# A change to a kernel

A Trainium2 kernel in raw Bass. Each change is traced through the code before it is run; then its result is given, and at the end why.

## The inputs

From the reference program:

~~~python
kernel_name = 'mk_xattn_ffn_d2_seqx_r8_369f1e'
~~~

The reference program's inputs, by name, type and shape:

~~~text
x: float32 [32, 64, 128]
ctx_1024: float32 [32, 64, 128]
mask_Bx1x1xS2_ff0: float32 [32, 1, 1, 64]
L0_xattn_w_q: float32 [128, 128]
L0_xattn_b_q: float32 [128]
L0_xattn_w_k: float32 [128, 128]
L0_xattn_b_k: float32 [128]
L0_xattn_w_v: float32 [128, 128]
L0_xattn_b_v: float32 [128]
L0_xattn_w_o: float32 [128, 128]
L0_xattn_b_o: float32 [128]
L0_ffn_shared_gate: float32 [128, 352]
L0_ffn_shared_up: float32 [128, 352]
L0_ffn_shared_down: float32 [352, 128]
L0_ffn_routed_gate: float32 [7, 128, 352]
L0_ffn_routed_up: float32 [7, 128, 352]
L0_ffn_routed_down: float32 [7, 352, 128]
L0_ffn_Wr: float32 [128, 7]
L0_ffn_routing_bias: float32 [7]
L1_xattn_tgt_bias: float32 [1, 1, 64, 64]
L1_xattn_src_wq: float32 [128, 128]
L1_xattn_src_bq: float32 [128]
L1_xattn_src_wk: float32 [128, 128]
L1_xattn_src_bk: float32 [128]
L1_xattn_src_wv: float32 [128, 128]
L1_xattn_src_bv: float32 [128]
L1_xattn_src_wo: float32 [128, 128]
L1_xattn_src_bo: float32 [128]
L1_xattn_tgt_wq: float32 [128, 128]
L1_xattn_tgt_bq: float32 [128]
L1_xattn_tgt_wk: float32 [128, 128]
L1_xattn_tgt_bk: float32 [128]
L1_xattn_tgt_wv: float32 [128, 128]
L1_xattn_tgt_bv: float32 [128]
L1_xattn_tgt_wo: float32 [128, 128]
L1_xattn_tgt_bo: float32 [128]
L1_xattn_lstm_w: float32 [384, 512]
L1_xattn_lstm_b: float32 [512]
L1_xattn_ffn_w1: float32 [128, 512]
L1_xattn_ffn_b1: float32 [512]
L1_xattn_ffn_w2: float32 [512, 128]
L1_xattn_ffn_b2: float32 [128]
L1_ffn_wg: float32 [128, 8]
L1_ffn_w1: float32 [8, 128, 512]
L1_ffn_b1: float32 [8, 512]
L1_ffn_w2: float32 [8, 512, 128]
L1_ffn_b2: float32 [8, 128]
~~~

## The kernel

This version passes the check below. Parts that the changes do not touch are left out, as marked.

~~~python
from contextlib import ExitStack
import concourse.bass as bass
import numpy as np
from concourse import mybir
F32 = mybir.dt.float32
U32 = mybir.dt.uint32
I32 = mybir.dt.int32
F32R = mybir.dt.float32r
ALU = mybir.AluOpType
ACT = mybir.ActivationFunctionType
AX = mybir.AxisListType
P = 128
D = 128
B, S = 32, 64
T = B * S
NT = T // P
H, DK = 16, 8
RG = 4
HR = H // RG
NC = H // 2
E0, HID = 8, 352
NR = E0 - 1
CH = [(0, 128), (128, 128), (256, 96)]
QUAD = 4
NCH = E0 * HID // P
CHUNKS = [(4 * f + e, c) for f in range(E0 // QUAD) for e in range(QUAD) for c in range(3 if e < QUAD - 1 else 2)]
LAST = {e: max(a for a, (x, _) in enumerate(CHUNKS) if x == e) for e in range(E0)}
E1, DFF = 8, 512
NF = DFF // P
CAP = int(1.25 * T / E1)
SL = [(0, 128), (128, 128), (256, 64)]
NSLOT = E1 * CAP
DR = D + 2
NOWHERE = 65536.0
QSCALE = float(DK) ** -0.5
EPS = 1e-5
GRP = T // 512
BURST = 20
WARM_LSTM = 1
BLK = 4
NBLK = S // BLK
NU0, NU1 = NT, 2 * NT
GROUPS = [(0, 4), (4, 8), (8, 11), (11, NT)]
ADDED_AT = [4 * hi + 7 for _, hi in GROUPS[:3]]
C_BQ, C_BK, C_BV = [0, 3, 6], [1, 4, 7], [2, 5, 8]
C_BO1, C_BO2 = 9, 10
C_LB, C_F1, C_B1 = 11, 15, 19
N_COLS = C_B1 + E1 * NF
def wait(eng, sem, value):
    if isinstance(value, int) and value <= 0:
        return
    eng.wait_ge(sem, value)
def steps(eng, n, step):
    step(0, 0)
    step(1, 1)
    if n > 4:
        with eng.Fori(1, n // 2 - 1) as g:
            step(2 * g, 0)
            step(2 * g + 1, 1)
    step(n - 2, 0)
    step(n - 1, 1)
def steps4(eng, n, step):
    for j in range(4):
        step(j, j)
    with eng.Fori(1, n // 4 - 1) as g:
        for j in range(4):
            step(4 * g + j, j)
    for j in range(4):
        step(n - 4 + j, j)
def steps_of_tiles(eng, step):
    def four(g):
        for j in range(4):
            step(4 * g + j, j, 2 * g + j // 2)
    four(0)
    with eng.Fori(1, NU1 // 4 - 1) as g:
        four(g)
    four(NU1 // 4 - 1)
def known(v, *values):
    return isinstance(v, int) and v in values
def build(nc, io, out):
    with ExitStack() as ctx:
        def sb(name, shape, dt=F32):
            return ctx.enter_context(nc.sbuf_tensor(name, shape, dt))
        def psum(name, shape):
            return ctx.enter_context(nc.psum_tensor(name, shape, F32))
        def sem(name):
            return ctx.enter_context(nc.semaphore(name))
        slots_in = nc.dram_tensor("slots_in", (NSLOT, DR), F32, kind="Internal").ap()
        x_mid = nc.dram_tensor("x_mid", (T, D), F32, kind="Internal").ap()
        X = sb("X", [P, NT, D])
# ... lines 91 to 96 left out
        XN = big[:, 4096:4096 + NT * DR].rearrange("p (i d) -> p i d", i=NT)
        G = [big[:, i * 512:i * 512 + 512].rearrange("p (t g b) -> p t g b", t=BLK, g=4) for i in range(2)]
# ... lines 99 to 116 left out
        sc = [sb(f"sc{i}", [P, H, S]) for i in range(2)]
        mx = [sb(f"mx{i}", [P, H]) for i in range(2)]
        PTs = [sb(f"PTs{i}", [P, NC, P]) for i in range(2)]
        rs = [sb(f"rs{i}", [P, H]) for i in range(2)]
        on = [sb(f"on{i}", [P, H, DK]) for i in range(2)]
        oT = [sb(f"oT{i}", [P, P]) for i in range(2)]
        xo = [sb(f"xo{i}", [P, D]) for i in range(2)]
        wat = sb("wat", [P, 12, D])
# ... lines 125 to 137 left out
        ident = sb("ident", [P, P])
# ... lines 139 to 142 left out
        before = small[:, 0:NR * NR]
# ... lines 144 to 161 left out
        with ExitStack() as parts_only:
            def part(name, n):
                return parts_only.enter_context(nc.sbuf_tensor(name, [P, n], F32R))
# ... lines 165 to 169 left out
        earlier = sb("earlier", [P, P])
# ... lines 171 to 177 left out
        SC = psum("SC", [P, RG, 512])
        PJ = psum("PJ", [P, 512])
        PT = psum("PT", [P, 2, 512])
        MI = psum("MI", [P, 512])
        TPB = [MI, PJ]
# ... lines 183 to 200 left out
        N_CONST, N_ATTN, N_MOE, N_LATE = 10, 1, 5, 8
        block = ctx.enter_context(nc.Block())
        @block.sync
        def _(sp):
            sp.dma_start(X[:, :, :], io["x"].rearrange("(i p) d -> p i d", p=P)).then_inc(s["x_loaded"], 16)
            for dst, src in ((ident, "ident"), (cols, "cols"), (hm, "hm"), (small, "small"), (rows, "rows"),
                             (rb, "rb"), (sooner, "sooner"), (wr, "wr"), (wg1, "wg1"), (token, "token")):
                sp.dma_start(dst[:].rearrange("p a b -> p (a b)") if len(dst.shape) == 3 else dst[:, :],
                             io[src]).then_inc(s["consts_loaded"], 16)
            sp.dma_start(wat[:, :, :], io["wat"]).then_inc(s["attn_w_loaded"], 16)
            def ctx_tile(i, p):
                sp.dma_start(kvs[p][:, :, :, :].rearrange("p b r s -> p (b r s)"), io["ctxT"][:, bass.ds(2 * i * P, 2 * P)]).then_inc(kv_loaded[p], 16)
            def load0(n, p):
                wait(sp, s["proj_done"], n - 1)
                ctx_tile(n, p)
            load0(0, 0)
# ... lines 217 to 234 left out
            def ctx_again(i):
                wait(sp, s["proj_done"], NU0 + 2 * i - 1)
                ctx_tile(i, 0)
            def expert_weights(e):
                sp.dma_start(w1s[:, bass.ds(e, 1), :].rearrange("p a f -> p (a f)"),
                             io["e1w1"][bass.ds(e * P, P), :]).then_inc(s["expert_w_loaded"], 16)
                sp.dma_start(w2s[:, bass.ds(e, 1), :, :].rearrange("p a c d -> p (a c) d"),
                             io["e1w2"][bass.ds(e * DFF, DFF), :].rearrange("(c p) d -> p c d", p=P)
                             ).then_inc(s["expert_w_loaded"], 16)
# ... lines 244 to 274 left out
        def _(pool):
            k = [0]
            def link(ins):
                k[0] += 1
                ins.then_inc(s["prep_step"], 1)
                pool.wait_ge(s["prep_step"], k[0])
# ... lines 281 to 290 left out
            def scaled(ap, factor):
                link(pool.tensor_scalar(ap, ap, factor, None, ALU.mult))
# ... lines 293 to 304 left out
            def resid(n, p):
                pool.wait_ge(s["xo_ready"], n + 1)
                xt = X[:, bass.ds(n, 1), :].rearrange("p a d -> p (a d)")
                pool.tensor_tensor(xt, xo[p][:, :], xt, ALU.add).then_inc(s["resid_done"], 1)
            def resid2(e, _):
                for u, (w, parts) in enumerate(((wg, wgP), (wu, wuP))):
                    resid(2 * e + u, u)
                    src, hi, lo = w[:, bass.ds(e, 1), :].rearrange("p a k -> p (a k)"), *(
                        part[:, bass.ds(e * HID, HID)] for part in parts)
                    pool.tensor_copy(hi, src).then_inc(s["w_rounded"], 1)
                    pool.wait_ge(s["w_rounded"], 2 * e + u + 1)
                    pool.tensor_tensor(lo, src, hi, ALU.subtract).then_inc(s["w_split"], 1)
            pool.sem_inc(s["resid_done"], 2)
# ... lines 318 to 329 left out
            def kv_copy(i):
                pool.wait_ge(s["proj_done"], NU0 + 2 * i)
                pool.tensor_copy(kvs[1][:, :, :, :], xnT[:, bass.ds(i * P, P)].rearrange("p (b s) -> p b s", b=2).unsqueeze(2)
                                 .broadcast_to([P, 2, 2, S])).then_inc(s["kv_copied"], 1)
            def tile(i, more):
                if more:
                    kv_copy(i + 1)
                pool.tensor_copy(xtm.rearrange("p (t b) -> p b t", b=B)[:, bass.ds(2 * i, 2), :],
                                 xnT[:, bass.ds(i * P, P)].rearrange("p (b t) -> p b t", b=2)).then_inc(s["xtm_copied"], 1)
            kv_copy(0)
            with pool.Fori(0, NT - 1) as i:
                tile(i, True)
            tile(NT - 1, False)
            pool.wait_ge(s["x_mid_loaded"], 64)
# ... lines 344 to 363 left out
        def _(pe):
            pe.wait_ge(s["consts_loaded"], 16 * N_CONST)
            def ln_pass(r, w_logits):
                def logits(q):
                    pe.wait_ge(s["ln_evacuated"], r * GRP + q + 1)
                    wait(pe, s["logits_copied"], (r // 2) * GRP + q - 1)
                    for t in range(4):
                        i = 4 * q + t
                        last = pe.matmul(SC[:, q % 2, 8 * t:8 * t + 8], xnT[:, i * P:i * P + P], w_logits,
                                         start=True, stop=True)
                    last.then_inc(s["logits_done"], 1)
                for q in range(GRP):
                    pe.wait_ge(s["ln_xn"], r * GRP + q + 1)
                    wait(pe, s["ln_evacuated"], r * GRP + q - 1)
                    for t in range(4):
                        last = pe.transpose(TPB[q % 2][:, t * P:t * P + P], xn[q % 2][:, t, :], ident[:, :])
                    last.then_inc(s["ln_transposed"], 1)
                    if w_logits is not None and q:
                        logits(q - 1)
                if w_logits is not None:
                    logits(GRP - 1)
            def proj(a, n, i, p):
                if a == 0 or a == 1:
                    cnt = (NU0 // 2 + i + 1) if a == 1 else None
                    if a == 1:
                        pe.wait_ge(kv_loaded[0], 16 * cnt)
                    elif isinstance(n, int):
                        pe.wait_ge(kv_loaded[p], 16 * (n // 2 + 1))
                    else:
                        pe.wait_ge(kv_loaded[p], 8 * (n - p) + 16)
                else:
                    pe.wait_ge(s["kv_copied"], i + 1)
                wait(pe, s["kexp_ready"], n)
                xt = xnT[:, bass.ds(i * P, P)]
                pe.matmul(PJ[:, 0:P], wat[:, 4 * a, :], xt, start=True, stop=True)
                pe.matmul(PJ[:, P:2 * P], wat[:, 4 * a + 1, :], kvs[p][:, :, 0, :], start=True, stop=True)
                for b in range(2):
                    last = pe.matmul(PJ[:, (2 + b) * P:(3 + b) * P], kvs[p][:, b, :, :].rearrange("p r s -> p (r s)"),
                                     wat[:, 4 * a + 2, :], start=True, stop=True)
                last.then_inc(s["proj_done"], 1)
            def keep_warm(bank, n):
                for _ in range(n):
                    pe.matmul(bank, warm[:, 0:P], warm[:, :], start=True, stop=True)
            def scores(n, p, read_sem, read_count):
                pe.wait_ge(s["q_ready"], n + 1)
                pe.wait_ge(s["kexp_ready"], n + 1)
                wait(pe, s[read_sem], read_count)
                for r in range(RG):
                    for b in range(2):
                        last = pe.matmul(SC[S * b:S * b + S, r, 0:HR * S], qT[p][32 * r:32 * r + 32, S * b:S * b + S],
                                         kexp[p][32 * r:32 * r + 32, :, S * b:S * b + S], start=True, stop=True)
                last.then_inc(s["scores_done"], 1)
            def probs_t(n, p):
                wait(pe, s["pt_copied"], n)
                pe.wait_ge(s["exp_done"], n + 1)
                for c in range(NC):
                    last = pe.transpose(PT[:, c // 4, (c % 4) * P:(c % 4) * P + P],
                                        sc[p][:, 2 * c:2 * c + 2, :], ident[:, :])
                last.then_inc(s["pt_done"], 1)
            def pv(n, p, v):
                pe.wait_ge(s["pt_copied"], n + 1)
                pe.wait_ge(s["v_copied"], n + 1)
                for c in range(NC):
                    for b in range(2):
                        last = pe.matmul(MI[S * b:S * b + S, 18 * c:18 * c + 18], PTs[p][:, c, S * b:S * b + S],
                                         vblk[v][:, c, b, :, :], start=True, stop=True)
                last.then_inc(s["pv_done"], 1)
            def out_t(n, p):
                pe.wait_ge(s["norm_done"], n + 1)
                pe.transpose(MI[:, 0:P], on[p][:, :, :], ident[:, :]).then_inc(s["ot_done"], 1)
            ln_pass(0, None)
            pe.wait_ge(s["attn_w_loaded"], 16 * N_ATTN)
            pe.wait_ge(s["prep_done"], 1)
            pe.wait_ge(s["ln_evacuated"], GRP)
            def out0(n, p):
                pe.wait_ge(s["ot_copied"], n + 1)
                pe.matmul(MI[:, 0:P], oT[p][:, :], wat[:, 3, :], start=True, stop=True).then_inc(s["wo_done"], 1)
            def step0(n, v):
                p = v % 2
                if not known(n, NU0 - 2, NU0 - 1):
                    proj(0, n + 2, n + 2, p)
                if not known(n, 0, 1):
                    out_t(n - 2, p)
                if not known(n, 0):
                    probs_t(n - 1, 1 - p)
                if not known(n, 0, 1):
                    out0(n - 2, p)
                if not known(n, NU0 - 1):
                    scores(n + 1, 1 - p, "soft_done", n + 1)
                if not known(n, 0):
                    wait(pe, s["xo_ready"], n - 1)
                    pv(n - 1, 1 - p, (v - 1) % 4)
            proj(0, 0, 0, 0)
            scores(0, 0, "soft_done", 0)
            proj(0, 1, 1, 1)
            steps4(pe, NU0, step0)
            out_t(NU0 - 2, 0)
            probs_t(NU0 - 1, 1)
            out0(NU0 - 2, 0)
            pe.wait_ge(s["xo_ready"], NU0 - 1)
            pv(NU0 - 1, 1, (NU0 - 1) % 4)
            out_t(NU0 - 1, 1)
            out0(NU0 - 1, 1)
            ln_pass(1, wr[:, :])
            pe.wait_ge(s["ln_evacuated"], 2 * GRP)
            pe.wait_ge(s["moe0_w_loaded"], 16 * N_MOE)
            pe.wait_ge(s["logits_copied"], GRP)
            keep_warm(SC[:, 3, :], BURST)
            pe.wait_ge(s["w_split"], 2 * E0)
            pe.wait_ge(s["x_split"], GRP)
            with pe.Fori(0, GRP) as q:
                xq = [part[:, bass.ds(q * 512, 512)] for part in xP]
                def product(bank, parts, o):
                    pairs = ((0, 0), (0, 1), (1, 0))
                    for j, (a, b) in enumerate(pairs):
                        last = pe.matmul(bank, parts[a][:, o:o + P], xq[b], start=(j == 0), stop=(j == 2))
                    return last
                def down(e):
                    pe.wait_ge(s["h_done"], q * NCH + LAST[e] + 1)
                    pe.wait_ge(s["acc_done"], q * E0 + e + 1)
                    for t in range(4):
                        for c, (_, w) in enumerate(CH):
                            h = hD[e // QUAD] if e % QUAD == QUAD - 1 and c == 2 else hT[e % 2][:, c, :]
                            last = pe.matmul(PT[:, e % 2, t * P:t * P + P], h[0:w, t * P:t * P + P],
                                             wd[0:w, e, c, :], start=(c == 0), stop=(c == 2))
                    last.then_inc(s["down_done"], 1)
# ... lines 490 to 499 left out
            for u in range(2):
                pe.matmul(SC[:, u, :], wat[:, 7 + 4 * u, :], lw[:, 1, :], start=True, stop=True)
            for g in range(4):
                last = pe.matmul(SC[:, 2, g:g + 1], lw[:, 1, g * P:g * P + P], cols[:, C_BO1:C_BO1 + 1],
                                 start=True, stop=True)
            last.then_inc(s["fold_done"], 1)
            ln_pass(2, None)
            def step1(m, v, i):
                n, p = NU0 + m, v % 2
                if not known(m, NU1 - 2, NU1 - 1):
                    proj(1 + p, n + 2, i + 1, p)
                if not known(m, 0, 1):
                    out_t(n - 2, p)
                if not known(m, 0):
                    probs_t(n - 1, 1 - p)
                if not known(m, NU1 - 1):
                    scores(n + 1, 1 - p, "biased_done", m + 1)
                if not known(m, 0):
                    pe.wait_ge(s["ot_copied"], n - 1)
                    pv(n - 1, 1 - p, (v - 1) % 4)
            pe.wait_ge(s["ln_evacuated"], 3 * GRP)
            pe.wait_ge(s["fold_copied"], 1)
            pe.wait_ge(s["l_bias_ready"], 1)
            proj(1, NU0, 0, 0)
            scores(NU0, 0, "biased_done", 0)
            proj(2, NU0 + 1, 0, 1)
            steps_of_tiles(pe, step1)
            NA = NU0 + NU1
            out_t(NA - 2, 0)
            probs_t(NA - 1, 1)
            pe.wait_ge(s["ot_copied"], NA - 1)
            pv(NA - 1, 1, 3)
            out_t(NA - 1, 1)
            OG = [MI, PJ]
            def gate_in(k, g):
                m = BLK * k + g
                wait(pe, s["g_copied"], m if m > BLK else m - 1)
                dst = SC[:, 2 + g % 2 if k == 0 else 2, 0:P]
                pe.matmul(dst, lw[:, 0, g * P:g * P + P], xtm[:, k * P:k * P + P], start=True, stop=False)
                pe.matmul(dst, lwo[:, 0, g * P:g * P + P], otm[0][:, k * P:k * P + P], start=False, stop=False)
                pe.matmul(dst, lwo[:, 1, g * P:g * P + P], otm[1][:, k * P:k * P + P], start=False, stop=True
                          ).then_inc(s["g_done"], 1)
            def preload(kp, j, copied):
                u = j % 2
                pe.wait_ge(s["g_copied"], copied)
                pe.matmul(SC[:, u, 0:3 * B], ident[:, :], G[kp][:, j, 0:3, :], start=True, stop=False)
                pe.matmul(OG[u][:, 0:B], ident[:, :], G[kp][:, j, 3, :], start=True, stop=False)
            def ffn_in(i, c, bank):
                pe.matmul(bank, f1[:, c * P:c * P + P], Hall[:, 4 * i:4 * i + 4, :], start=True, stop=True
                          ).then_inc(s["f_done"], 1)
            def ffn_out(i, c, bank):
                pe.wait_ge(s["relu_done"], 4 * i + c + 1)
                last = pe.matmul(bank, F1T[i % 2][:, c, :], f2[:, c, :], start=(c == 0), stop=(c == 3))
                if c == 3:
                    last.then_inc(s["f2_done"], 1)
            def rows_t(a, lo, hi):
                pe.wait_ge(s["ln_xn"], 3 * GRP + a + 1)
                wait(pe, s["rows_copied"], a)
                for i in range(lo, hi):
                    bank = PT[:, 1, (i - lo) * P:(i - lo) * P + P] if i - lo < 4 else PJ[:, 0:P]
                    last = pe.transpose(bank, XN[:, i, 0:D], ident[:, :])
                last.then_inc(s["rows_transposed"], 1)
            def rows_logits(a, lo, hi, bank):
                pe.wait_ge(s["rows_evacuated"], a + 1)
                for i in range(lo, hi):
                    o = 8 * (i - GROUPS[a][0])
                    last = pe.matmul(bank[:, o:o + 8], xnT[:, i * P:i * P + P], wg1[:, :], start=True, stop=True)
                if hi == GROUPS[a][1]:
                    last.then_inc(s["rows_logits"], 1)
            def lstm_step(k, kp, j, more):
# ... lines 570 to 575 left out
                last.then_inc(s["gates_done"], 1)
                pe.matmul(OG[u][:, 0:B], lw[:, 2, 3 * P:4 * P], h_old, start=False, stop=True
                          ).then_inc(s["o_gate_done"], 1)
                if j < BLK - 1:
# ... lines 580 to 586 left out
                for a in range(3):
# ... lines 588 to 590 left out
                    elif t == ADDED_AT[a] + 12:
                        rows_logits(a, lo, min(lo + 3, hi), PT[:, 1, :])
                    elif t == ADDED_AT[a] + 13 and hi - lo > 3:
                        rows_logits(a, lo + 3, hi, PT[:, 1, :])
                if k >= 2:
                    if j == 0:
                        wait(pe, s["f_added"], k - 2)
                    ffn_out(k - 2, j, PT[:, 0, 0:P])
                if k >= 1:
                    wait(pe, s["relu_done"], 4 * (k - 1) + j)
                    ffn_in(k - 1, j, SC[:, 3, 0:P])
                else:
                    keep_warm(PT[:, 0, :], WARM_LSTM)
            def lstm_pair(g, more):
                for kp in range(2):
                    for j in range(BLK):
                        lstm_step(2 * g + kp, kp, j, more - kp)
            keep_warm(SC[:, 2, :], BURST)
            pe.wait_ge(s["biased_done"], NU1)
            pe.wait_ge(s["xtm_copied"], NT)
            pe.wait_ge(s["ot_copied"], NA)
            for g in range(BLK):
                gate_in(0, g)
            gate_in(1, 0)
            pe.wait_ge(s["pt_copied"], NA)
            preload(0, 0, BLK)
            for g in range(NBLK // 2):
                lstm_pair(g, 3 if g < NBLK // 2 - 1 else 1)
            pe.wait_ge(s["h_ready"], S + 1)
            pe.wait_ge(s["o_done"], S)
            for c in range(4):
                if c == 3:
                    pe.wait_ge(s["relu_done"], 4 * (NT - 1))
                ffn_in(NT - 1, c, SC[:, c, 0:P])
            pe.wait_ge(s["f_added"], NT - 2)
            for c in range(4):
                ffn_out(NT - 2, c, PT[:, 0, 0:P])
            for c in range(4):
                ffn_out(NT - 1, c, MI[:, 0:P])
            rows_t(3, 11, NT)
            pe.wait_ge(s["last_evacuated"], 1)
            rows_logits(3, 11, NT, SC[:, 0, :])
            pe.wait_ge(s["onehot_ready"], 1)
            hot = r3[:, :, :].rearrange("p i e -> p (i e)")
            pe.matmul(PT[:, 0, 0:P], earlier[:, :], hot, start=True, stop=True)
            pe.matmul(PJ[:, 0:P], sooner[:, :], hot, start=True, stop=True)
            pe.matmul(MI[:, 0:P], same_b[:, :], hot, start=True, stop=True).then_inc(s["count_done"], 1)
            def expert_in(e, p):
                pe.wait_ge(xin_loaded[e], 32)
                wait(pe, s["xin_copied"], e - 1)
                for c, (o, w) in enumerate(SL):
                    last = pe.transpose(PT[:, p, o:o + w], xin[e][0:w, c, 0:D], ident[0:w, 0:w])
                last.then_inc(s["xin_transposed"], 1)
            def expert_mid(e, p):
                pe.wait_ge(s["xin_copied"], e + 1)
                for c in range(NF):
                    if c % 2 == 0:
                        wait(pe, s["e1_relu_a"], 2 * e - 1 + c // 2)
                    else:
                        wait(pe, s["e1_relu_v"], 2 * e - 1 + c // 2)
                    pe.matmul(SC[:, c, 0:CAP], w1s[:, e, c * P:c * P + P], xsT[p][:, :], start=True, stop=True
                              ).then_inc(s["e1_done"], 1)
            def expert_out(e, p):
                pe.wait_ge(s["e1_relu_a"], 2 * e + 2)
                pe.wait_ge(s["e1_relu_v"], 2 * e + 2)
                wait(pe, s["y_biased"], e - 1)
                for t, (o, w) in enumerate(SL):
                    for c in range(NF):
                        last = pe.matmul(TPB[p][0:w, t * P:t * P + P], hE[p][:, c, o:o + w], w2s[:, e, c, :],
                                         start=(c == 0), stop=(c == NF - 1))
                last.then_inc(s["e2_done"], 1)
            def expert(e, p):
                expert_mid(e, p)
                if not (isinstance(e, int) and e == E1 - 1):
                    expert_in(e + 1, 1 - p)
                expert_out(e, p)
# ... lines 667 to 674 left out
        def _(act):
            act.wait_ge(s["prep_done"], 1)
            def ln_pass(r):
                for q in range(GRP):
                    act.wait_ge(s["ln_transposed"], r * GRP + q + 1)
                    if r == 1:
                        act.activation(xP[0][:, q * 512:q * 512 + 512], TPB[q % 2][:, :], ACT.Copy)
                    act.activation(xnT[:, q * 512:q * 512 + 512], TPB[q % 2][:, :], ACT.Copy
                                   ).then_inc(s["ln_evacuated"], 1)
            def q_copy(a, n, p):
                act.wait_ge(s["proj_done"], n + 1)
                act.activation(qT[p][:, :], PJ[:, 0:P], ACT.Identity, bias=cols[:, C_BQ[a]:C_BQ[a] + 1],
                               scale=QSCALE).then_inc(s["q_ready"], 1)
            def v_copy(n, v):
                wait(act, s["pv_done"], n - 3)
                for h in range(2):
                    src = PJ[64 * h:64 * h + 64, 2 * P:4 * P].rearrange("p (b c h d) -> p c b h d", b=2, c=NC, h=2)
                    last = act.activation(vblk[v][64 * h:64 * h + 64, :, :, h, 0:DK], src[:, :, :, h, :], ACT.Copy)
                last.then_inc(s["v_copied"], 1)
            def exp(n, p):
                act.wait_ge(s["soft_done"], n + 1)
                act.activation(sc[p][:, :, :], sc[p][:, :, :], ACT.Exp).then_inc(s["exp_done"], 1)
            def pt_copy(n, p):
                act.wait_ge(s["pt_done"], n + 1)
                for h in range(2):
                    last = act.activation(PTs[p][:, 4 * h:4 * h + 4, :], PT[:, h, :].rearrange("p (c t) -> p c t", c=4),
                                          ACT.Copy)
                last.then_inc(s["pt_copied"], 1)
            def ot_copy(a, n, p):
                act.wait_ge(s["ot_done"], n + 1)
                act.activation(oT[p][:, :], MI[:, 0:P], ACT.Identity, bias=cols[:, C_BV[a]:C_BV[a] + 1]
                               ).then_inc(s["ot_copied"], 1)
            def otm_copy(n, u, i):
                act.wait_ge(s["ot_done"], n + 1)
                act.activation(otm[u].rearrange("p (t b) -> p b t", b=B)[:, bass.ds(2 * i, 2), :],
                               MI[:, 0:P].rearrange("p (b t) -> p b t", b=2), ACT.Identity,
                               bias=cols[:, C_BV[1 + u]:C_BV[1 + u] + 1]).then_inc(s["ot_copied"], 1)
            ln_pass(0)
            def xo_copy(n, p):
                act.wait_ge(s["wo_done"], n + 1)
                act.wait_ge(s["resid_done"], n + 1)
                act.activation(xo[p][:, :], MI[:, 0:P], ACT.Copy).then_inc(s["xo_ready"], 1)
            def step0(n, v):
                p = v % 2
                if not known(n, 0, 1):
                    ot_copy(0, n - 2, p)
                if not known(n, NU0 - 2, NU0 - 1):
                    q_copy(0, n + 2, p)
                    v_copy(n + 2, (v + 2) % 4)
                if not known(n, 0):
                    pt_copy(n - 1, 1 - p)
                if not known(n, 0, 1):
                    xo_copy(n - 2, p)
                exp(n, p)
            for n in range(2):
                q_copy(0, n, n)
                v_copy(n, n)
            steps4(act, NU0, step0)
            ot_copy(0, NU0 - 2, 0)
            pt_copy(NU0 - 1, 1)
            xo_copy(NU0 - 2, 0)
            ot_copy(0, NU0 - 1, 1)
            xo_copy(NU0 - 1, 1)
            ln_pass(1)
            act.wait_ge(s["route_step"], 1)
            act.activation(r1[:, :, 0:NR], r1[:, :, 0:NR], ACT.Exp, scale=-1.0).then_inc(s["sig_ready"], 1)
            with act.Fori(0, GRP) as q:
                for a in range(NCH):
                    act.wait_ge(s["gu_done"], q * NCH + a + 1)
                    act.activation(sg[a % 2], SC[:, a % 2, :], ACT.Silu).then_inc(s["silu_done"], 1)
            act.wait_ge(s["fold_done"], 1)
            for u in range(2):
                last = act.activation(lwo[:, u, :], SC[:, u, :], ACT.Copy)
            last.then_inc(s["fold_copied"], 1)
            ln_pass(2)
            def step1(m, v, i):
                n, p = NU0 + m, v % 2
                if not known(m, 0, 1):
                    otm_copy(n - 2, p, i - 1)
                if not known(m, NU1 - 2, NU1 - 1):
                    q_copy(1 + p, n + 2, p)
                    v_copy(n + 2, (v + 2) % 4)
                if not known(m, 0):
                    pt_copy(n - 1, 1 - p)
                exp(n, p)
            for u in range(2):
# ... lines 761 to 763 left out
            otm_copy(NU0 + NU1 - 2, 0, NT - 1)
            pt_copy(NU0 + NU1 - 1, 1)
            otm_copy(NU0 + NU1 - 1, 1, NT - 1)
            def g_copy(k, kp, g):
                act.wait_ge(s["g_done"], BLK * k + g + 1)
                act.activation(G[kp][:, :, g, :], SC[:, 2 + g % 2 if k == 0 else 2, 0:P].rearrange("p (t b) -> p t b", t=BLK), ACT.Identity,
                               bias=l_bias[:, g:g + 1]).then_inc(s["g_copied"], 1)
            def relu(i, c, bank):
                act.wait_ge(s["f_done"], 4 * i + c + 1)
                act.activation(F1T[i % 2][:, c, :], bank, ACT.Relu, bias=cols[:, C_F1 + c:C_F1 + c + 1]
                               ).then_inc(s["relu_done"], 1)
            def lstm_pair(g, more):
                for kp in range(2):
                    for j in range(BLK):
                        k = 2 * g + kp
                        t, u = BLK * k + j, j % 2
                        act.wait_ge(s["gates_done"], t + 1)
                        act.activation(th[u][:, 0:3, :], SC[:, u, 0:3 * B].rearrange("p (g b) -> p g b", g=3), ACT.Tanh
                                       ).then_inc(s["tanh_done"], 1)
                        act.wait_ge(s["o_gate_done"], t + 1)
                        act.activation(th[u][:, 3, :], [MI, PJ][u][:, 0:B], ACT.Tanh).then_inc(s["o_done"], 1)
                        if t >= 5:
                            relu((t - 5) // 4, (t - 5) % 4, SC[:, 3, 0:P])
                        act.wait_ge(s["c_done"], t + 1)
                        act.activation(tc[u][:, :], c2[u][:, :], ACT.Tanh, scale=0.5).then_inc(s["tc_done"], 1)
                        if j < BLK - 1 and more - kp > 0:
                            g_copy(k + 1, 1 - kp, j + 1)
                        elif j == BLK - 1 and more - kp > 1:
                            g_copy(k + 2, kp, 0)
# ... lines 793 to 800 left out
            act.wait_ge(s["rows_transposed"], 4)
            act.activation(xnT[:, 11 * P:15 * P], PT[:, 1, :], ACT.Copy).then_inc(s["rows_evacuated"], 1)
            act.wait_ge(s["gate_step"], 2)
            act.activation(r1[:, :, :], r1[:, :, :], ACT.Exp).then_inc(s["gexp_ready"], 1)
            def xin_copy(e, p):
                act.wait_ge(s["xin_transposed"], e + 1)
                act.activation(xsT[p][:, :], PT[:, p, 0:CAP], ACT.Copy).then_inc(s["xin_copied"], 1)
            def expert(e, p):
                wait(act, s["e2_done"], e - 1)
                for c in (0, 2):
                    act.wait_ge(s["e1_done"], NF * e + c + 1)
                    act.activation(hE[p][:, c, :], SC[:, c, 0:CAP], ACT.Relu,
                                   bias=cols[:, bass.ds(C_B1 + NF * e + c, 1)]).then_inc(s["e1_relu_a"], 1)
                if not (isinstance(e, int) and e == E1 - 1):
                    xin_copy(e + 1, 1 - p)
            def y_scale(e, p):
                act.wait_ge(s["y_biased"], e + 1)
                for c, (_, w) in enumerate(SL):
                    last = act.activation(yo[p][0:w, c, :], yo[p][0:w, c, :], ACT.Copy, scale=xin[e][0:w, c, D:D + 1])
                last.then_inc(s["y_ready"], 1)
            xin_copy(0, 0)
# ... lines 822 to 827 left out
        def _(dve):
            dve.wait_ge(s["x_loaded"], 16)
            newton = [0]
            def link(ins):
                newton[0] += 1
                ins.then_inc(s["ln_newton"], 1)
                dve.wait_ge(s["ln_newton"], newton[0])
            def moments(a, b):
                link(dve.tensor_tensor(mean[:, a:b], st[:, a:b, 1], st[:, a:b, 4], ALU.add))
                link(dve.tensor_scalar(mean[:, a:b], mean[:, a:b], 0.5, None, ALU.mult))
                link(dve.tensor_tensor(nw[:, a:b], st[:, a:b, 1], st[:, a:b, 4], ALU.subtract))
                link(dve.scalar_tensor_tensor(nw[:, a:b], nw[:, a:b], 0.25, nw[:, a:b], ALU.mult, ALU.mult))
            def variance(a, b):
                link(dve.tensor_tensor(var[:, a:b], st[:, a:b, 2], st[:, a:b, 5], ALU.add))
                link(dve.scalar_tensor_tensor(var[:, a:b], var[:, a:b], 1.0 / D, nw[:, a:b], ALU.mult, ALU.add))
                link(dve.tensor_scalar(var[:, a:b], var[:, a:b], EPS, None, ALU.add))
            def first_guess(a, b):
                link(dve.tensor_scalar(guess[:, a:b], var[:, a:b].bitcast(I32), 1, None, ALU.logical_shift_right))
                link(dve.tensor_scalar(rstd[:, a:b].bitcast(I32), guess[:, a:b], -1.0, float(0x5F3759DF), ALU.mult,
                                       ALU.add))
            def refine(a, b):
                link(dve.scalar_tensor_tensor(nw[:, a:b], rstd[:, a:b], -0.5, rstd[:, a:b], ALU.mult, ALU.mult))
                link(dve.tensor_tensor(nw[:, a:b], nw[:, a:b], var[:, a:b], ALU.mult))
                link(dve.scalar_tensor_tensor(rstd[:, a:b], nw[:, a:b], 1.5, rstd[:, a:b], ALU.add, ALU.mult))
            def rsqrt(a, b):
                moments(a, b)
                variance(a, b)
                first_guess(a, b)
                for _ in range(3):
                    refine(a, b)
            def ln_pass(r, copy_logits):
                def stats(i, p):
                    dve.bn_stats(st[:, bass.ds(i, 1), :].rearrange("p a d -> p (a d)"),
                                 X[:, bass.ds(i, 1), :].rearrange("p a d -> p (a d)")).then_inc(s["ln_stats"], 1)
                steps(dve, NT, stats)
                dve.wait_ge(s["ln_stats"], (r + 1) * NT)
                rsqrt(0, NT)
                def logits(q):
                    dve.wait_ge(s["logits_done"], (r // 2) * GRP + q + 1)
                    dve.tensor_copy(lg[:, 4 * q:4 * q + 4, :],
                                    SC[:, q % 2, 0:32].rearrange("p (i e) -> p i e", i=4)
                                    ).then_inc(s["logits_copied"], 1)
                for q in range(GRP):
                    wait(dve, s["ln_transposed"], r * GRP + q - 1)
                    for t in range(4):
                        i = 4 * q + t
                        last = dve.tensor_scalar(xn[q % 2][:, t, :], X[:, i, :], mean[:, i:i + 1], rstd[:, i:i + 1],
                                                 ALU.subtract, ALU.mult)
                    last.then_inc(s["ln_xn"], 1)
                    if copy_logits and q > 1:
                        logits(q - 2)
                if copy_logits:
                    logits(GRP - 2)
                    logits(GRP - 1)
            def front(a, n, p):
                dve.wait_ge(s["q_ready"], n + 1)
                dve.wait_ge(s["v_copied"], n + 1)
                wait(dve, s["scores_done"], n - 1)
                k_in = PJ[:, P:2 * P].unsqueeze(1).broadcast_to([P, HR, P])
                alone = hm[:, :].unsqueeze(2).broadcast_to([P, HR, P])
                dve.scalar_tensor_tensor(kexp[p][:, :, :], k_in, cols[:, C_BK[a]:C_BK[a] + 1], alone, ALU.add, ALU.mult
                ).then_inc(s["kexp_ready"], 1)
            def soft(a, n, p, bias, between):
                dve.wait_ge(s["scores_done"], n + 1)
                ps = SC[:, :, 0:HR * S].rearrange("p r (j k) -> p r j k", j=HR)
                t = sc[p][:, :, :]
                t4 = t.rearrange("p (r j) k -> p r j k", r=RG)
                if a == 0:
                    dve.tensor_reduce(mx[p][:, :].rearrange("p (r j) -> p r j", r=RG), ps, AX.X, ALU.max
                                      ).then_inc(s["max_done"], 1)
                    between()
                    wait(dve, s["pt_done"], n - 1)
                    dve.wait_ge(s["max_done"], n + 1)
                    dve.tensor_tensor(t4, ps, mx[p][:, :].rearrange("p (r j) -> p r j", r=RG).unsqueeze(3).broadcast_to(
                        [P, RG, HR, S]), ALU.subtract).then_inc(s["soft_done"], 1)
                else:
                    wait(dve, s["pt_done"], n - 1)
                    dve.tensor_tensor(t4, ps, bias.broadcast_to([P, H, S]).rearrange("p (r j) k -> p r j k", r=RG), ALU.add
                                      ).then_inc(s["biased_done"], 1)
                    between()
                    dve.wait_ge(s["biased_done"], n - NU0 + 1)
                    dve.tensor_reduce(mx[p][:, :], t, AX.X, ALU.max).then_inc(s["max_done"], 1)
                    dve.wait_ge(s["max_done"], n + 1)
                    dve.tensor_tensor(t, t, mx[p][:, :].unsqueeze(2).broadcast_to([P, H, S]), ALU.subtract
                                      ).then_inc(s["soft_done"], 1)
            def norm(n, p):
                dve.wait_ge(s["pv_done"], n + 1)
                o = MI[:, 0:18 * NC].rearrange("p (h d) -> p h d", h=H)
                dve.reciprocal(rs[p][:, :].unsqueeze(2), o[:, :, DK:DK + 1]).then_inc(s["recip_done"], 1)
                dve.wait_ge(s["recip_done"], n + 1)
                wait(dve, s["ot_done"], n - 1)
                dve.tensor_tensor(on[p][:, :, :], o[:, :, 0:DK], rs[p][:, :].unsqueeze(2).broadcast_to([P, H, DK]),
                                  ALU.mult).then_inc(s["norm_done"], 1)
            ln_pass(0, False)
            dve.wait_ge(s["prep_done"], 1)
            front(0, 0, 0)
            front(0, 1, 1)
            def step0(n, v):
                p = v % 2
                soft(0, n, p, None, lambda: known(n, 0, 1) or norm(n - 2, p))
                if not known(n, NU0 - 2, NU0 - 1):
                    front(0, n + 2, p)
            steps4(dve, NU0, step0)
            norm(NU0 - 2, 0)
            norm(NU0 - 1, 1)
            dve.wait_ge(s["resid_done"], NU0 + 2)
            ln_pass(1, True)
            dve.wait_ge(s["logits_copied"], GRP)
            dve.tensor_tensor(r1[:, :, 0:NR], lg[:, :, 0:NR], rb[:, :].unsqueeze(1).broadcast_to([P, NT, NR]),
                              ALU.mult).then_inc(s["route_one"], 1)
            dve.wait_ge(s["route_one"], 1)
            dve.tensor_scalar(r1[:, :, 0:NR], r1[:, :, 0:NR], -88.0, None, ALU.max).then_inc(s["route_step"], 1)
            dve.wait_ge(s["sig_ready"], 1)
            dve.tensor_scalar(r5[:, :, 0:NR], r1[:, :, 0:NR], 1.0, None, ALU.add).then_inc(s["route_one"], 1)
            dve.wait_ge(s["route_one"], 2)
            dve.reciprocal(r2[:, :, 0:NR], r5[:, :, 0:NR]).then_inc(s["route_one"], 1)
            dve.wait_ge(s["route_one"], 3)
            pr = r2[:, :, 0:NR]
            p_j = pr.unsqueeze(2).broadcast_to([P, NT, NR, NR])
            p_e = pr.unsqueeze(3).broadcast_to([P, NT, NR, NR])
            dve.tensor_tensor(ra[:, :, :, :], p_j, p_e, ALU.is_gt)
# ... lines 949 to 970 left out
            with dve.Fori(0, GRP) as q:
                def acc(e):
# ... lines 973 to 975 left out
                    if e == 0:
                        x4 = X[:, bass.ds(4 * q, 4), :].rearrange("p a d -> p (a d)")
                        dve.tensor_tensor(x4, PT[:, e % 2, :], x4, ALU.add).then_inc(s["acc_done"], 1)
                        return
                    for t in range(4):
                        xt = X[:, bass.ds(4 * q + t, 1), :].rearrange("p a d -> p (a d)")
                        w = r4[:, bass.ds(4 * q + t, 1), e - 1:e].rearrange("p a e -> p (a e)")
                        last = dve.scalar_tensor_tensor(xt, PT[:, e % 2, t * P:t * P + P], w, xt, ALU.mult, ALU.add)
                    last.then_inc(s["acc_done"], 1)
                for a, (e, c) in enumerate(CHUNKS):
# ... lines 986 to 1001 left out
            def step1(m, v, i):
                n, p = NU0 + m, v % 2
                soft(1 + p, n, p, tb[:, :].unsqueeze(1) if p else msk[:, bass.ds(i, 1), :],
                     lambda: known(m, 0, 1) or norm(n - 2, p))
                if not known(m, NU1 - 2, NU1 - 1):
                    front(1 + p, n + 2, p)
            front(1, NU0, 0)
            front(2, NU0 + 1, 1)
            steps_of_tiles(dve, step1)
            norm(NU0 + NU1 - 2, 0)
            norm(NU0 + NU1 - 1, 1)
            def add_tile(i, bank):
                dve.wait_ge(s["f2_done"], i + 1)
                xt = X[:, i, :]
                dve.tensor_tensor(xt, bank, xt, ALU.add).then_inc(s["f_added"], 1)
            def tile_stats(i):
                dve.wait_ge(s["f_added"], i + 1)
                dve.bn_stats(st[:, i, :], X[:, i, :]).then_inc(s["ln_stats"], 1)
            def row(i):
                return dve.tensor_scalar(XN[:, i, 0:D], X[:, i, :], mean[:, i:i + 1], rstd[:, i:i + 1],
                                         ALU.subtract, ALU.mult)
            def copy_logits(a):
                lo, hi = GROUPS[a]
                src = PT[:, 1, :] if a < 3 else SC[:, 0, :]
                dve.wait_ge(s["rows_logits"], a + 1)
                dve.tensor_copy(lg[:, lo:hi, :], src[:, 0:8 * (hi - lo)].rearrange("p (i e) -> p i e", e=E1)
                                ).then_inc(s["rows_copied"], 1)
            def of_group(a, lo, hi, r):
# ... lines 1030 to 1044 left out
                elif r == 11:
                    dve.wait_ge(s["rows_transposed"], a + 1)
                    dve.tensor_copy(xnT[:, lo * P:hi * P], PT[:, 1, 0:(hi - lo) * P]).then_inc(s["rows_evacuated"], 1)
                elif r == 14:
                    copy_logits(a)
# ... lines 1050 to 1084 left out
            def link(ins):
                k[0] += 1
                ins.then_inc(s["gate_step"], 1)
                dve.wait_ge(s["gate_step"], k[0])
            def wide(v):
                return v[:, :].unsqueeze(2).broadcast_to([P, NT, E1])
# ... lines 1091 to 1125 left out
            def expert(e, p):
                dve.wait_ge(xin_loaded[e], 32)
                dve.tensor_scalar(home[:, e, 0:2], xin[e][:, 0:2, D + 1], NOWHERE, None, ALU.add)
                dve.tensor_scalar(home[0:64, e, 2:3], xin[e][0:64, 2, D + 1:D + 2], NOWHERE, None, ALU.add)
                wait(dve, s["e2_done"], e - 1)
                for c in (1, 3):
                    dve.wait_ge(s["e1_done"], NF * e + c + 1)
                    dve.tensor_scalar(hE[p][:, c, :], SC[:, c, 0:CAP], cols[:, bass.ds(C_B1 + NF * e + c, 1)], 0.0,
                                      ALU.add, ALU.max).then_inc(s["e1_relu_v"], 1)
                dve.wait_ge(s["e2_done"], e + 1)
                wait(dve, y_added[p], 48 * (e // 2))
                bias = b2r[:, bass.ds(e, 1), :]
                dve.tensor_tensor(yo[p][:, 0:2, :], TPB[p][:, 0:2 * P].rearrange("p (c d) -> p c d", c=2),
# ... lines 1139 to 1144 left out
def kernel(**inputs):
# ... lines 1146 to 1203 left out
    for name, arr in io.items():
        arr = _np.ascontiguousarray(arr)
        arrays[f"in_{name}"] = arr
        aps[name] = nc.dram_tensor(f"in_{name}", arr.shape, _mybir.dt.from_np(arr.dtype), kind="ExternalInput").ap()
    out = nc.dram_tensor("out_dram", (T, D), F32, kind="ExternalOutput").ap()
# ... lines 1209 to 1212 left out
~~~

## The check

Each version is built for the chip and then run in the instruction-level simulator with its race detector on. The run must end, and the outputs must be finite and agree with the reference within bounds. A version can fail by a data race, a semaphore race, a deadlock, NaN or inf, wrong values, a read of memory that it has not written, or a refusal by the build. The simulator fills memory that was never written with NaN and refuses most reads of bytes that still belong to an earlier tile.

## Change 1, to the kernel above

~~~diff
--- before.py
+++ after.py
@@ -414,16 +414,18 @@
                                          kexp[p][32 * r:32 * r + 32, :, S * b:S * b + S], start=True, stop=True)
                 last.then_inc(s["scores_done"], 1)
             def probs_t(n, p):
-                wait(pe, s["pt_copied"], n)
+                wait(pe, s["pt_copied"], 2 * n)
                 pe.wait_ge(s["exp_done"], n + 1)
-                for c in range(NC):
-                    last = pe.transpose(PT[:, c // 4, (c % 4) * P:(c % 4) * P + P],
-                                        sc[p][:, 2 * c:2 * c + 2, :], ident[:, :])
-                last.then_inc(s["pt_done"], 1)
+                for h in range(2):
+                    for c in range(4):
+                        last = pe.transpose(PT[:, h, c * P:c * P + P], sc[p][:, 8 * h + 2 * c:8 * h + 2 * c + 2, :],
+                                            ident[:, :])
+                    last.then_inc(s["pt_done"], 1)
             def pv(n, p, v):
-                pe.wait_ge(s["pt_copied"], n + 1)
                 pe.wait_ge(s["v_copied"], n + 1)
                 for c in range(NC):
+                    if c % 4 == 0:
+                        pe.wait_ge(s["pt_copied"], 2 * n + 1 + c // 4)
                     for b in range(2):
                         last = pe.matmul(MI[S * b:S * b + S, 18 * c:18 * c + 18], PTs[p][:, c, S * b:S * b + S],
                                          vblk[v][:, c, b, :, :], start=True, stop=True)
@@ -437,31 +439,39 @@
             pe.wait_ge(s["ln_evacuated"], GRP)
             def out0(n, p):
                 pe.wait_ge(s["ot_copied"], n + 1)
-                pe.matmul(MI[:, 0:P], oT[p][:, :], wat[:, 3, :], start=True, stop=True).then_inc(s["wo_done"], 1)
+                wait(pe, s["xo_ready"], n)
+                pe.matmul(MI[:, P:2 * P], oT[p][:, :], wat[:, 3, :], start=True, stop=True).then_inc(s["wo_done"], 1)
             def step0(n, v):
                 p = v % 2
-                if not known(n, NU0 - 2, NU0 - 1):
-                    proj(0, n + 2, n + 2, p)
-                if not known(n, 0, 1):
-                    out_t(n - 2, p)
                 if not known(n, 0):
                     probs_t(n - 1, 1 - p)
-                if not known(n, 0, 1):
-                    out0(n - 2, p)
                 if not known(n, NU0 - 1):
                     scores(n + 1, 1 - p, "soft_done", n + 1)
+                if not known(n, 0, 1):
+                    pe.wait_ge(s["norm_done"], n - 1)
+                    if not known(n, 2):
+                        out0(n - 3, 1 - p)
+                    out_t(n - 2, p)
+                if not known(n, NU0 - 3, NU0 - 2, NU0 - 1):
+                    proj(0, n + 3, n + 3, 1 - p)
                 if not known(n, 0):
-                    wait(pe, s["xo_ready"], n - 1)
+                    wait(pe, s["ot_copied"], n - 1)
+                    wait(pe, s["xo_ready"], n - 2)
                     pv(n - 1, 1 - p, (v - 1) % 4)
             proj(0, 0, 0, 0)
             scores(0, 0, "soft_done", 0)
             proj(0, 1, 1, 1)
+            proj(0, 2, 2, 0)
             steps4(pe, NU0, step0)
+            probs_t(NU0 - 1, 1)
+            pe.wait_ge(s["norm_done"], NU0 - 1)
+            out0(NU0 - 3, 1)
             out_t(NU0 - 2, 0)
-            probs_t(NU0 - 1, 1)
+            pe.wait_ge(s["ot_copied"], NU0 - 1)
+            pe.wait_ge(s["xo_ready"], NU0 - 2)
+            pv(NU0 - 1, 1, (NU0 - 1) % 4)
+            pe.wait_ge(s["norm_done"], NU0)
             out0(NU0 - 2, 0)
-            pe.wait_ge(s["xo_ready"], NU0 - 1)
-            pv(NU0 - 1, 1, (NU0 - 1) % 4)
             out_t(NU0 - 1, 1)
             out0(NU0 - 1, 1)
             ln_pass(1, wr[:, :])
@@ -612,7 +622,7 @@
             for g in range(BLK):
                 gate_in(0, g)
             gate_in(1, 0)
-            pe.wait_ge(s["pt_copied"], NA)
+            pe.wait_ge(s["pt_copied"], 2 * NA)
             preload(0, 0, BLK)
             for g in range(NBLK // 2):
                 lstm_pair(g, 3 if g < NBLK // 2 - 1 else 1)
@@ -695,11 +705,10 @@
                 act.wait_ge(s["soft_done"], n + 1)
                 act.activation(sc[p][:, :, :], sc[p][:, :, :], ACT.Exp).then_inc(s["exp_done"], 1)
             def pt_copy(n, p):
-                act.wait_ge(s["pt_done"], n + 1)
                 for h in range(2):
-                    last = act.activation(PTs[p][:, 4 * h:4 * h + 4, :], PT[:, h, :].rearrange("p (c t) -> p c t", c=4),
-                                          ACT.Copy)
-                last.then_inc(s["pt_copied"], 1)
+                    act.wait_ge(s["pt_done"], 2 * n + 1 + h)
+                    act.activation(PTs[p][:, 4 * h:4 * h + 4, :], PT[:, h, :].rearrange("p (c t) -> p c t", c=4),
+                                   ACT.Copy).then_inc(s["pt_copied"], 1)
             def ot_copy(a, n, p):
                 act.wait_ge(s["ot_done"], n + 1)
                 act.activation(oT[p][:, :], MI[:, 0:P], ACT.Identity, bias=cols[:, C_BV[a]:C_BV[a] + 1]
@@ -713,25 +722,26 @@
             def xo_copy(n, p):
                 act.wait_ge(s["wo_done"], n + 1)
                 act.wait_ge(s["resid_done"], n + 1)
-                act.activation(xo[p][:, :], MI[:, 0:P], ACT.Copy).then_inc(s["xo_ready"], 1)
+                act.activation(xo[p][:, :], MI[:, P:2 * P], ACT.Copy).then_inc(s["xo_ready"], 1)
             def step0(n, v):
                 p = v % 2
-                if not known(n, 0, 1):
-                    ot_copy(0, n - 2, p)
                 if not known(n, NU0 - 2, NU0 - 1):
                     q_copy(0, n + 2, p)
                     v_copy(n + 2, (v + 2) % 4)
                 if not known(n, 0):
                     pt_copy(n - 1, 1 - p)
                 if not known(n, 0, 1):
-                    xo_copy(n - 2, p)
+                    ot_copy(0, n - 2, p)
+                if not known(n, 0, 1, 2):
+                    xo_copy(n - 3, 1 - p)
                 exp(n, p)
             for n in range(2):
                 q_copy(0, n, n)
                 v_copy(n, n)
             steps4(act, NU0, step0)
+            pt_copy(NU0 - 1, 1)
             ot_copy(0, NU0 - 2, 0)
-            pt_copy(NU0 - 1, 1)
+            xo_copy(NU0 - 3, 1)
             xo_copy(NU0 - 2, 0)
             ot_copy(0, NU0 - 1, 1)
             xo_copy(NU0 - 1, 1)
@@ -887,7 +897,7 @@
                 alone = hm[:, :].unsqueeze(2).broadcast_to([P, HR, P])
                 dve.scalar_tensor_tensor(kexp[p][:, :, :], k_in, cols[:, C_BK[a]:C_BK[a] + 1], alone, ALU.add, ALU.mult
                 ).then_inc(s["kexp_ready"], 1)
-            def soft(a, n, p, bias, between):
+            def soft(a, n, p, bias, between=None):
                 dve.wait_ge(s["scores_done"], n + 1)
                 ps = SC[:, :, 0:HR * S].rearrange("p r (j k) -> p r j k", j=HR)
                 t = sc[p][:, :, :]
@@ -895,16 +905,18 @@
                 if a == 0:
                     dve.tensor_reduce(mx[p][:, :].rearrange("p (r j) -> p r j", r=RG), ps, AX.X, ALU.max
                                       ).then_inc(s["max_done"], 1)
-                    between()
-                    wait(dve, s["pt_done"], n - 1)
+                    if between is not None:
+                        between()
+                    wait(dve, s["pt_done"], 2 * (n - 1))
                     dve.wait_ge(s["max_done"], n + 1)
                     dve.tensor_tensor(t4, ps, mx[p][:, :].rearrange("p (r j) -> p r j", r=RG).unsqueeze(3).broadcast_to(
                         [P, RG, HR, S]), ALU.subtract).then_inc(s["soft_done"], 1)
                 else:
-                    wait(dve, s["pt_done"], n - 1)
+                    wait(dve, s["pt_done"], 2 * (n - 1))
                     dve.tensor_tensor(t4, ps, bias.broadcast_to([P, H, S]).rearrange("p (r j) k -> p r j k", r=RG), ALU.add
                                       ).then_inc(s["biased_done"], 1)
-                    between()
+                    if between is not None:
+                        between()
                     dve.wait_ge(s["biased_done"], n - NU0 + 1)
                     dve.tensor_reduce(mx[p][:, :], t, AX.X, ALU.max).then_inc(s["max_done"], 1)
                     dve.wait_ge(s["max_done"], n + 1)
@@ -924,7 +936,9 @@
             front(0, 1, 1)
             def step0(n, v):
                 p = v % 2
-                soft(0, n, p, None, lambda: known(n, 0, 1) or norm(n - 2, p))
+                soft(0, n, p, None)
+                if not known(n, 0, 1):
+                    norm(n - 2, p)
                 if not known(n, NU0 - 2, NU0 - 1):
                     front(0, n + 2, p)
             steps4(dve, NU0, step0)
~~~

### Trace

1. The hunks, in order.
 - PE `probs_t`: waits `pt_copied` at `2 * n`, and works in two halves with one `pt_done` each (PT banks 0 and 1).
 - PE `pv`: waits `pt_copied` per half.
 - PE `out0`: writes `MI[:, P:2 * P]` and waits `xo_ready` at n.
 - PE `step0`, prologue and epilogue: reordered. `proj` runs three ahead, and `out0` lags by three.
 - PE before `preload`: waits `2 * NA`.
 - ACT `pt_copy`: per half. `xo_copy` reads MI columns 128:256. `step0` and epilogue are reordered.
 - DVE `soft`: optional `between`, `pt_done` doubled. `norm` moves after `soft` in `step0`.

2. `probs_t` slices. For h=1, c=0, the source is `sc[p][:, 8:10, :]` and the output is `PT[:, 1, 0:128]`. The old c=4 gave the same pair. All eight pairs match.

3. Are the doubled counts consistent? Tile n raises `pt_done` to 2n+1 and 2n+2, and `pt_copy` waits exactly those. `probs_t(0)` waits nothing, `probs_t(5)` waits `pt_copied` 10 and `probs_t(47)` waits 94. `soft(n)` waits 2(n-1), meaning `probs_t(n-2)` is complete, the last reader of `sc[p]`. `pv(n)` waits 2n+1 before c=0 and 2n+2 before c=4. The final wait is 96 for 48 tiles. ACT reads PT bank 0 while PE writes bank 1, so these are separate banks. Lines 761 to 763 and other gaps are left out; no use there can be judged.

4. Does `PTs` get overwritten early? `pt_copy(n-1)` waits for the first half of `probs_t(n-1)`, issued after `pv(n-3)`. The Trainium skill's TensorE page states that matmuls start and complete in program order, so `pv(n-3)` is finished. That closes it, for `step1` as well.

5. `proj` one tile earlier. The prologue issues proj 0, scores 0, proj 1, proj 2. `proj(2)` waits `kexp_ready` 2, and `front(1)` waited `q_ready` 2 and `v_copied` 2, so all PJ reads are over. In step n, `proj(n+3)` waits `kexp_ready` n+3. Its `front(n+2)` waited for both ACT copies. `q_copy(n+2)` overwrites `qT[p]` after `proj_done` n+3; `proj(n+2)` was issued after `scores(n)`, the previous reader. `kexp[p]` is guarded by `scores_done` n+1. For odd tile 7, `kv_loaded[1]` is awaited at 8*(7-1)+16 = 64, the fourth load. `load0(n)` needs only `proj_done` n-1 in its printed line; part of the loader is left out. The last call is `proj(15)` at n=12, sixteen tiles in all.

6. Can the new order deadlock? Step 0: PE `scores(1)` needs `soft(0)`, which needs `scores(0)`. `proj(3)` needs `front(2)`, which needs ACT `q_copy(2)` and `v_copy(2)`, served by `proj(2)`. Step 1: `probs_t(0)` needs `exp(0)`, `scores(2)` needs `soft(1)`, and `pv(0)` needs both halves of `pt_copy(0)`. Step 2: `norm(0)` follows `soft(2)`, whose `scores(2)` was issued in PE step 1. `out_t(0)` needs `norm_done` 1, then `ot_copy(0)`, then `pv(1)`. Middle step 8: `out0(5)` needs `ot_copied` 6 from ACT step 7 and `xo_ready` 5 from `xo_copy(4)` in ACT step 7. `pv(7)` needs `ot_copied` 7 and `xo_ready` 6 from ACT step 8, whose inputs are issued earlier in PE step 8. No cycle appears.

7. Do the new MI columns overlap `pv`? `pv` writes 18*8 = 144 columns, so 128:144 is shared with `out0`. `out0(n-3)` follows `norm_done` n-1, meaning `norm(n-2)` has read the old values. `pv(n-1)` follows `xo_ready` n-2, meaning `xo_copy(n-3)` is over. At n=8 these are 7 and 6. Bytes are ordered in the loop.

8. Bank access in the loop. PE issues `out0(n-3)` then `out_t(n-2)`, both into bank MI. Could `xo_copy(n-3)` read while `out_t(n-2)` writes? ACT first runs `ot_copy(0, n-2, p)`, which waits `ot_done` n-1, and only then `xo_copy`. ACT is strict FIFO, so both reads come after both writes. `pv(n-1)` waits for both copies. `norm` sits between `pv_done` and `norm_done`, with no ACT read of MI in between. The loop is safe.

9. Other buffers. `ot_copy(n-2)` writes `oT[p]` after `out_t(n-2)`, which is later on PE than `out0(n-4)`. `xo_copy(n-3)` waits `resid_done` n-2; with the initial 2, that means `resid(n-5)` is done, the previous reader of that parity. `on[p]` waits `ot_done` n-3, meaning `out_t(n-4)`. All closed by these counts.

10. The epilogue, NU0=16. The last loop step leaves `pv(14)`. PE then runs `probs_t(15)`, waits `norm_done` 15, `out0(13)`, `out_t(14)`, waits `ot_copied` 15 and `xo_ready` 14, `pv(15)`, waits `norm_done` 16, `out0(14)`, `out_t(15)`, `out0(15)`. ACT runs `pt_copy(15)`, `ot_copy(14)`, `xo_copy(13)`, `xo_copy(14)`, `ot_copy(15)`, `xo_copy(15)`. For the first pair, `ot_copy(14)` waits `ot_done` 15, so it follows the loop pattern.

11. The second pair: is `xo_copy(14)` ordered with `out_t(15)`? ACT waits `wo_done` 15, which `out0(14)` raises, and `resid_done` 15, meaning `resid(12)`, which can be long past. It then reads `MI[:, P:2 * P]`. PE's next instruction is `pe.transpose(MI[:, 0:P], on[p][:, :, :], ident[:, :])`. Its only wait is `norm_done` 16, already met before `out0(14)`. `ot_copy(15)`, the wait that would hold ACT until the transpose ends, comes after `xo_copy(14)` here, not before. PE does not wait `xo_ready` 15 until `out0(15)`. So neither waits for the other.

12. Do they share a bank? MI is [P, 512] fp32, exactly one 2 KiB bank, and both instructions span all four quadrants. The columns are disjoint, 0:128 against 128:256. The Trainium skill's PSUM page says a TensorE write and a ScalarE read in one bank and quadrant collide even on disjoint columns, and the chip does not arbitrate. PE starts the transpose straight behind `out0(14)`, just when `wo_done` 15 releases ACT, so overlap is likely as well as unordered. The removed code had `pe.wait_ge(s["xo_ready"], NU0 - 1)` between `out0(14)` and the next MI write; that wait is gone.

13. After that, `out0(15)` waits `ot_copied` 16 and `xo_ready` 15, so it is ordered with both copies. `ln_pass(1)` reaches MI only after `ln_xn`, which DVE raises after `resid_done` 18, meaning every `xo_copy` has been consumed. No further fault there.

14. Weighing: counts, slices, byte hazards and progress hold. The one fault is the unordered MI access of `xo_copy(14)` and `out_t(15)` in the drain of the first attention, a PSUM bank conflict independent of data. Its values would be right if no overlap were flagged, so the forecast depends on the bank rule being enforced, which the check's race detector is expected to do.

Verdict before the run: it fails with a data race (chance of passing: 10 in 100).

### Result

The version failed with a data race.

~~~text
PsumBankConflict: PSUM bank conflict (core 0): Activation READ(MI) and the earlier PE WRITE(MI) both use PSUM bank 7, partitions 0-31, and nothing orders them: the earlier instruction is PE instruction #623 and engine Activation is only synchronized with PE instructions through #622.
Prior Instruction I-1339 :  PE Matmult wait:S[norm_done]>=16 out=[dt.float32@MI_set:[[512, 128], [1, 128]]] in=[dt.float32@ident_set:[[128, 128], [1, 128]], dt.float32@on1_set:[[128, 128], [1, 128]]] start_tensor_calc=True stop_tensor_calc=True is_transpose=True tile_size=(128, 128) tile_position=(0, 0)  update:S[ot_done]++1
Current Instruction I-4069 : ACT Activation wait:S[resid_done]>=15 out=[dt.float32@xo0_set:[[128, 128], [1, 128]]] in=[dt.float32@MI_set+128:[[512, 128], [1, 128]], 0, 1, 0] func=ActivationFunctionType.Copy  update:S[xo_ready]++1
~~~

## Trying a fix

Steps 11 and 12 found it. PE #623 is `out_t(15)`, with `norm_done` 16. The Activation with `resid_done` 15, reading MI+128 into xo0, is `xo_copy(14)`; `wo_done` 15 synchronizes it only through #622, `out0(14)`. Waiting `xo_ready` 15 before `out_t(15)` restores the order.

~~~diff
--- before.py
+++ after.py
@@ -473,4 +473,5 @@
             pe.wait_ge(s["norm_done"], NU0)
             out0(NU0 - 2, 0)
+            pe.wait_ge(s["xo_ready"], NU0 - 1)
             out_t(NU0 - 1, 1)
             out0(NU0 - 1, 1)
~~~

`xo_copy(14)` raises `xo_ready` to 15, so PE starts `out_t(15)` only after that read of MI. No cycle forms: the copy needs `out0(14)`, already issued, and `resid_done` 15, which rests on `resid(12)`. ACT runs it before `ot_copy(15)`. The loop and the first drain pair already order their bank accesses. What remains is a fault that the first message hid, perhaps at a left-out line using the doubled counts. Chance of passing: 88 in 100.

The patched version passed the check.

The run confirms that the wait for `xo_ready` 15 removes the conflict and lets the drain end; no hidden fault showed, though the patched version was not run on a chip. The patch cures the fault. It gives up only the possible overlap of `out_t(15)` with `xo_copy(14)`, which the bank rule forbids anyway. No run tested the change's other hunks alone.

## Why change 1 failed

PSUM accesses of two engines have to be ordered by bank and 32-partition quadrant, not by column. The PSUM page of the Trainium skill gives this rule and says the chip does not arbitrate, so where the two overlap on a chip, the run can end with error 1004 and the reader mostly gets wrong data.

The earlier kernel was protected by `pe.wait_ge(s["xo_ready"], NU0 - 1)` between `out0(NU0 - 2, 0)` and the next write of `MI`.

The trace in hindsight. The forecast before the first run was right. Steps 11 and 12 decided it, and both hold. The recount agrees: `resid_done` 15 means `resid(12)` with the initial 2, and `out0(15)` waits `ot_copied` 16 and `xo_ready` 15.

Step 14 left open whether the checker enforces the bank rule on disjoint columns; the result settles that it does. The patched version, which adds only one wait on PE, supports steps 3 to 10 and 13 as far as the simulator checks. Step 3 and step 5 set aside left-out lines without resting the verdict on them.

To carry over. When an access moves within a PSUM bank, or the waits or the order around it change, check by bank and quadrant that any two accesses by different engines are ordered, two reads included, and redo this for the epilogue, where the order of the copies may differ from the loop's.
